# A change to a kernel

A Trainium2 kernel in raw Bass. Each change is traced through the code before it is run; then its result is given, and at the end why.

## The inputs

From the reference program:

~~~python
kernel_name = 'mk_xattn_ffn_d4_seqx_r8_2e6fd9'
~~~

The reference program's inputs, by name, type and shape:

~~~text
x: float32 [16, 128, 128]
ctx_1024: float32 [16, 128, 128]
mask_BxS2_bk0: bool [16, 128]
L0_xattn_wq: float32 [128, 128]
L0_xattn_bq: float32 [128]
L0_xattn_wk: float32 [128, 128]
L0_xattn_bk: float32 [128]
L0_xattn_wv: float32 [128, 128]
L0_xattn_bv: float32 [128]
L0_xattn_wo: float32 [128, 128]
L0_xattn_bo: float32 [128]
L0_ffn_w_r1: float32 [128, 32]
L0_ffn_b_r1: float32 [32]
L0_ffn_w_r2: float32 [32, 8]
L0_ffn_b_r2: float32 [8]
L0_ffn_w_h1: float32 [128, 32]
L0_ffn_b_h1: float32 [32]
L0_ffn_w_h2: float32 [32, 1]
L0_ffn_b_h2: float32 [1]
L0_ffn_expert_w1: float32 [8, 256, 64]
L0_ffn_expert_b1: float32 [8, 64]
L0_ffn_expert_w2: float32 [8, 64, 384]
L0_ffn_expert_b2: float32 [8, 384]
L0_ffn_w_s1: float32 [256, 64]
L0_ffn_b_s1: float32 [64]
L0_ffn_w_s2: float32 [64, 384]
L0_ffn_b_s2: float32 [384]
L0_ffn_shared_weight: float32 []
L0_ffn_w_f1: float32 [128, 256]
L0_ffn_b_f1: float32 [256]
L0_ffn_w_f2: float32 [256, 128]
L0_ffn_b_f2: float32 [128]
L0_ffn_integration_weight: float32 [128]
L0_ffn_mu: float32 [128]
L1_xattn_Wq: float32 [128, 128]
L1_xattn_bq: float32 [128]
L1_xattn_Wk: float32 [128, 128]
L1_xattn_bk: float32 [128]
L1_xattn_Wv: float32 [128, 128]
L1_xattn_bv: float32 [128]
L1_xattn_Wo: float32 [128, 128]
L1_xattn_bo: float32 [128]
L1_xattn_w1: float32 [64, 3]
L1_xattn_b1: float32 [64]
L1_xattn_w2: float32 [64, 64]
L1_xattn_b2: float32 [64]
L1_xattn_w3: float32 [1, 64]
L1_xattn_b3: float32 [1]
L1_ffn_router_w: float32 [128, 14]
L1_ffn_w1: float32 [14, 128, 256]
L1_ffn_b1: float32 [14, 256]
L1_ffn_w2: float32 [14, 256, 128]
L1_ffn_b2: float32 [14, 128]
L2_xattn_Wq1: float32 [128, 128]
L2_xattn_Wk1: float32 [128, 128]
L2_xattn_Wv1: float32 [128, 128]
L2_xattn_Wq2: float32 [128, 128]
L2_xattn_Wk2: float32 [128, 128]
L2_xattn_Wv2: float32 [128, 128]
L2_xattn_fc1_w: float32 [128, 128]
L2_xattn_fc1_b: float32 [128]
L2_xattn_fc2_w: float32 [128, 128]
L2_xattn_fc2_b: float32 [128]
L2_xattn_ln1_g: float32 [128]
L2_xattn_ln1_b: float32 [128]
L2_xattn_ln2_g: float32 [128]
L2_xattn_ln2_b: float32 [128]
L2_xattn_ln3_g: float32 [128]
L2_xattn_ln3_b: float32 [128]
L2_ffn_w_q: float32 [2048, 128]
L2_ffn_keys: float32 [8, 32, 2, 128]
L2_ffn_expert_down: float32 [1024, 128]
L2_ffn_expert_up: float32 [1024, 128]
L2_ffn_norm_w: float32 [128]
L3_xattn_Wq: float32 [128, 128]
L3_xattn_Wk: float32 [128, 128]
L3_xattn_Wv: float32 [128, 128]
L3_xattn_Wo: float32 [128, 128]
L3_xattn_bo: float32 [128]
L3_ffn_weight: float32 [128, 128]
L3_ffn_gate_w: float32 [8, 128]
L3_ffn_lora_U: float32 [8, 16, 128]
L3_ffn_lora_V: float32 [8, 128, 16]
~~~

## The kernel

This version passes the check below. Parts that the changes do not touch are left out, as marked.

~~~python
import concourse.bass as bass
from concourse import mybir
from contextlib import ExitStack, contextmanager
import math
F32 = mybir.dt.float32
BF16 = mybir.dt.bfloat16
U8 = mybir.dt.uint8
U32 = mybir.dt.uint32
ALU = mybir.AluOpType
ACT = mybir.ActivationFunctionType
AX = mybir.AxisListType
B, S, D = 16, 128, 128
NH, HD = 16, 8
P = 128
T = 2
# ... lines 16 to 26 left out
NCH = B * S // CH
@contextmanager
def cleared_semaphores(nc):
    taken = []
    def new_semaphore(name):
        taken.append(nc.alloc_semaphore(name=name))
# ... lines 33 to 38 left out
        self.place = {}
# ... lines 40 to 63 left out
class Chain:
    def __init__(self, eng, sem, per_pass):
        self.eng, self.sem, self.per_pass = eng, sem, per_pass
        self.i, self.n = 0, 0
    def begin(self, i):
        self.i, self.n = i, 0
    def __call__(self, ins):
        self.n += 1
        ins.then_inc(self.sem, 1)
        self.eng.wait_ge(self.sem, self.i * self.per_pass + self.n)
    def end(self):
        assert self.n == self.per_pass, (self.n, self.per_pass)
def layernorm(nc, m, tag, rms_gain=None):
    x, xnT, identity = m["x"], m["xnT"], m["identity"]
    with cleared_semaphores(nc) as new_semaphore, ExitStack() as ctx:
        def sb(name, shape):
            return ctx.enter_context(nc.sbuf_tensor(f"{tag}_{name}", shape, F32))
        def sem(name):
            return new_semaphore(f"{tag}_{name}")
# ... lines 83 to 90 left out
        pool_step = sem("pool_step")
# ... lines 92 to 153 left out
    x, xnT, ctxT, identity = m["x"], m["xnT"], m["ctxT"], m["identity"]
    PAIRS, KINDS, AHEAD = 2, 4, 5
    with cleared_semaphores(nc) as new_semaphore, ExitStack() as ctx:
        def sb(name, shape):
            return ctx.enter_context(nc.sbuf_tensor(f"{tag}_{name}", shape, F32))
        def ps(name, shape):
            return ctx.enter_context(nc.psum_tensor(f"{tag}_{name}", shape, F32))
        def sem(name):
            return new_semaphore(f"{tag}_{name}")
# ... lines 163 to 183 left out
        o_flipped, flat_stored, out_made, added = sem("o_flipped"), sem("flat_stored"), sem("out_made"), sem("added")
# ... lines 185 to 268 left out
            def flip(b):
                pe.wait_ge(max_taken, 2 * b + 2)
                if b >= 2:
                    pe.wait_ge(v_stored, b - 1)
                if b == 0:
                    pe.wait_ge(stored, KINDS)
                nc.tensor.transpose(side_ps[:, 0, :], neg_max[b % 2][:, :], identity[:, :]).then_inc(max_flipped, 1)
            def weigh(c):
                pe.wait_ge(past_kept if causal else exp_done, 2 * c + 2)
                pe.wait_ge(v_stored, c + 1)
                if c >= 2:
                    pe.wait_ge(added, c - 1)
                for t in range(T):
                    for j in range(J):
                        for g in range(G):
                            ins = mm(o_ps[c % 2][32 * g:32 * g + 32, t, :],
                                     v[c % 2][:, G * t + g, j:j + 2, :].rearrange("p a c -> p (a c)"),
                                     probs[c % 2][:, g, j, t, :], start=(j == 0), stop=(j == J - 1))
                ins.then_inc(pv_done, 1)
            def turn(c):
                pe.wait_ge(o_stored, c + 1)
                for t in range(T):
                    ins = nc.tensor.transpose(o_ps[c % 2][:, T + t, :], o[:, t, :], identity[:, :])
                ins.then_inc(o_turned, 1)
# ... lines 293 to 301 left out
            def project_out(c):
                pe.wait_ge(flat_stored, c + 1)
                mm(o_ps[c % 2][:, 1, :], o_flat[:, :], w["wo"][:, :], start=True, stop=True).then_inc(out_made, 1)
# ... lines 305 to 400 left out
            def add(c):
                dve.wait_ge(bo_added, c // 4 + 1)
                dve.wait_ge(out_made, c + 1)
                V.tensor_tensor(x[:, c, :], x[:, c, :], o_ps[c % 2][:, 1, :], ALU.add).then_inc(added, 1)
# ... lines 405 to 421 left out
        def sb(name, shape):
            m[name] = ctx.enter_context(nc.sbuf_tensor(f"{tag}_{name}", shape, F32))
# ... lines 424 to 434 left out
    x, xnT, ctxT, identity = m["x"], m["xnT"], m["ctxT"], m["identity"]
# ... lines 436 to 438 left out
        def sb(name, shape):
            return ctx.enter_context(nc.sbuf_tensor(f"{tag}_{name}", shape, F32))
        def ps(name, shape):
            return ctx.enter_context(nc.psum_tensor(f"{tag}_{name}", shape, F32))
        def sem(name):
            return new_semaphore(f"{tag}_{name}")
# ... lines 445 to 447 left out
        sums = sb("sums", [P, S])
# ... lines 449 to 455 left out
        summed, sums_stored, sums_turned, sums_kept = sem("summed"), sem("sums_stored"), sem("sums_turned"), sem("sums_kept")
# ... lines 457 to 523 left out
            def flip(b):
                pe.wait_ge(max_taken, 2 * b + 2)
                if b:
                    pe.wait_ge(q_shifted, b)
                else:
                    pe.wait_ge(stored, KINDS)
                nc.tensor.transpose(side_ps[:, 0, :], neg_max[b % 2][:, :], identity[:, :]).then_inc(max_flipped, 1)
# ... lines 531 to 541 left out
            def turn(c):
                pe.wait_ge(sums_stored, c + 1)
                nc.tensor.transpose(sums_ps[c % 2][:, 1, :], sums[:, :], identity[:, :]).then_inc(sums_turned, 1)
# ... lines 545 to 627 left out
        def sb(name, shape):
            return ctx.enter_context(nc.sbuf_tensor(f"{tag}_{name}", shape, F32))
        def ps(name, shape):
            return ctx.enter_context(nc.psum_tensor(f"{tag}_{name}", shape, F32))
# ... lines 632 to 637 left out
        own = sb("own", [P, B, T, HT])
# ... lines 639 to 642 left out
        sums_made, means_made = new_semaphore(f"{tag}_sums_made"), new_semaphore(f"{tag}_means_made")
# ... lines 644 to 707 left out
def attend_tempered(nc, m, w, tag, meanwhile):
    x, ctxT, identity, q_all, k_heads = m["x"], m["ctxT"], m["identity"], m["q_all"], m["k_heads"]
    with cleared_semaphores(nc) as new_semaphore, ExitStack() as ctx:
        def sb(name, shape):
            return ctx.enter_context(nc.sbuf_tensor(f"{tag}_{name}", shape, F32))
        def ps(name, shape):
            return ctx.enter_context(nc.psum_tensor(f"{tag}_{name}", shape, F32))
        def sem(name):
            return new_semaphore(f"{tag}_{name}")
# ... lines 717 to 724 left out
        scored, exp_done = sem("scored"), sem("exp_done")
        v_projected, v_stored, pv_done, o_stored = sem("v_projected"), sem("v_stored"), sem("pv_done"), sem("o_stored")
        o_turned, step, o_scaled = sem("o_turned"), sem("step"), sem("o_scaled")
        o_flipped, flat_stored, out_made, added = sem("o_flipped"), sem("flat_stored"), sem("out_made"), sem("added")
# ... lines 729 to 777 left out
            def turn(c):
                pe.wait_ge(o_stored, c + 1)
                for t in range(T):
                    ins = nc.tensor.transpose(o_ps[c % 2][:, T + t, :], o[:, t, :], identity[:, :])
                ins.then_inc(o_turned, 1)
# ... lines 783 to 786 left out
            def project_out(c):
                pe.wait_ge(flat_stored, c + 1)
                mm(o_ps[c % 2][:, 1, :], o_flat[:, :], w["wo"][:, :], start=True, stop=True).then_inc(out_made, 1)
# ... lines 790 to 852 left out
            def add(c):
                dve.wait_ge(bo_added, c // 4 + 1)
                dve.wait_ge(out_made, c + 1)
                V.tensor_tensor(x[:, c, :], x[:, c, :], o_ps[c % 2][:, 1, :], ALU.add).then_inc(added, 1)
# ... lines 857 to 870 left out
def refine_experts(nc, m, w, tag, meanwhile):
    E, HID, PAIRS, PARTS, ITERS, DT = 8, 64, 4, 3, 2, 0.1
# ... lines 873 to 875 left out
    x, xnT, identity = m["x"], m["xnT"], m["identity"]
    layernorm(nc, m, tag + "_ln")
    with cleared_semaphores(nc) as new_semaphore, ExitStack() as ctx:
        def sb(name, shape, dt=F32):
            return ctx.enter_context(nc.sbuf_tensor(f"{tag}_{name}", shape, dt))
        def sem(name):
            return new_semaphore(f"{tag}_{name}")
        def ps(name):
            return ctx.enter_context(nc.psum_tensor(f"{tag}_{name}", [P, CH], F32))
        route = sb("route", [33, CH])
        logits = sb("logits", [P, 4, E])
        best = sb("best", [P, 4, 8])
# ... lines 888 to 903 left out
        soft, push, keep = sb("soft", [P, CH]), sb("push", [P, CH]), sb("keep", [P, CH])
        moved = sb("moved", [P, CH])
        v_new, move, part = sb("v_new", [P, CH]), sb("move", [P, CH]), sb("part", [P, CH])
# ... lines 907 to 933 left out
        act_step, dve_step = sem("act_step"), sem("dve_step")
# ... lines 935 to 953 left out
        def _(pe):
            def mm(out, lhs, rhs, start=True, stop=True):
                return nc.tensor.matmul(out, lhs, rhs, start=start, stop=stop)
            def hide(i, it, layers, features):
                for n in range(0, len(layers), 2):
                    both = layers[n:n + 2]
# ... lines 960 to 1114 left out
        def _(dve):
# ... lines 1116 to 1133 left out
            with dve.Fori(0, NCH) as i:
# ... lines 1135 to 1236 left out
                xs = x[:, bass.ds(i * 4, 4), :]
# ... lines 1238 to 1240 left out
def top1_experts(nc, m, w, tag, meanwhile):
    E, FT = 14, 2
    NT = E * FT
    RING = 4
    x, xnT, identity = m["x"], m["xnT"], m["identity"]
    layernorm(nc, m, tag + "_ln")
    with cleared_semaphores(nc) as new_semaphore, ExitStack() as ctx:
        def sb(name, shape, dt=F32):
            return ctx.enter_context(nc.sbuf_tensor(f"{tag}_{name}", shape, dt))
        def sem(name):
            return new_semaphore(f"{tag}_{name}")
        def ps(name):
            return ctx.enter_context(nc.psum_tensor(f"{tag}_{name}", [P, CH], F32))
# ... lines 1254 to 1258 left out
        best, best_at, at = sb("best", [P, 4, 8]), sb("best_at", [P, 4, 8], U32), sb("at", [P, 4])
# ... lines 1260 to 1273 left out
        dve_step, act_step = sem("dve_step"), sem("act_step")
# ... lines 1275 to 1282 left out
        def _(pe):
# ... lines 1284 to 1288 left out
            with pe.Fori(0, NCH) as i:
# ... lines 1290 to 1295 left out
                def first(n):
# ... lines 1297 to 1306 left out
                def second(n):
# ... lines 1308 to 1334 left out
        def _(act):
            A = nc.scalar
# ... lines 1337 to 1357 left out
        def _(dve):
# ... lines 1359 to 1362 left out
            with dve.Fori(0, NCH) as i:
# ... lines 1364 to 1393 left out
                for q in range(4):
                    xb = x[:, i * 4 + q, :]
# ... lines 1396 to 1399 left out
def gated_lora(nc, m, w, tag, meanwhile):
    E, R = 8, 16
    x, xnT, identity = m["x"], m["xnT"], m["identity"]
    layernorm(nc, m, tag + "_ln")
    with cleared_semaphores(nc) as new_semaphore, ExitStack() as ctx:
        def sb(name, shape):
            return ctx.enter_context(nc.sbuf_tensor(f"{tag}_{name}", shape, F32))
        def ps(name, shape):
            return ctx.enter_context(nc.psum_tensor(f"{tag}_{name}_ps", shape, F32))
# ... lines 1409 to 1413 left out
        flip_ps, out_ps = ps("flip", [P, 4, S]), [ps(f"out{k}", [P, 4, S]) for k in range(2)]
        gated, projected, below_made, exps_made, step = \
            [new_semaphore(f"{tag}_{n}") for n in ("gated", "projected", "below_made", "exps_made", "step")]
        low_made, flipped, flip_stored, out_made, added = \
            [new_semaphore(f"{tag}_{n}") for n in ("low_made", "flipped", "flip_stored", "out_made", "added")]
# ... lines 1419 to 1423 left out
        def _(pe):
# ... lines 1425 to 1432 left out
            for i in range(NCH):
# ... lines 1434 to 1440 left out
                if i >= 2:
                    pe.wait_ge(added, i - 1)
# ... lines 1443 to 1447 left out
                ins.then_inc(out_made, 1)
        @block.scalar
        def _(act):
            act.wait_ge(below_made, 1)
            nc.scalar.activation(exps[:, :, :], below[:, :, :], ACT.Exp).then_inc(exps_made, 1)
            for i in range(NCH):
                act.wait_ge(flipped, i + 1)
                nc.scalar.copy(low_t[i][:, :, :], flip_ps[:, :, :]).then_inc(flip_stored, 1)
        @block.vector
        def _(dve):
            V = nc.vector
            chain = Chain(dve, step, 0)
            def add(i):
                dve.wait_ge(out_made, i + 1)
                xs = x[:, 4 * i:4 * i + 4, :]
                V.tensor_tensor(xs, xs, out_ps[i % 2][:, :, :], ALU.add).then_inc(added, 1)
# ... lines 1464 to 1467 left out
            V.tensor_tensor(below[:, :, :], gate_ps[:, :, 0:E], each_gate(neg_top), ALU.add).then_inc(below_made, 1)
# ... lines 1469 to 1472 left out
            for i in range(NCH):
                dve.wait_ge(projected, i + 1)
                V.tensor_tensor(low[i].rearrange("p q e r -> p (q e) r"),
                                low_ps[i].rearrange("p q (e r) -> p (q e) r", r=R),
                                gate[:, 4 * i:4 * i + 4, :].rearrange("p q e -> p (q e)").unsqueeze(2)
                                .broadcast_to([P, 4 * E, R]), ALU.mult).then_inc(low_made, 1)
# ... lines 1479 to 1482 left out
def two_attentions(nc, m, w, tag, meanwhile):
    x, xnT, ctxT, identity = m["x"], m["xnT"], m["ctxT"], m["identity"]
    layernorm(nc, m, tag + "_ln")
    with cleared_semaphores(nc) as new_semaphore, ExitStack() as ctx:
# ... lines 1487 to 1492 left out
        def stream(n):
            st = Stream()
            def sb(name, shape):
                return ctx.enter_context(nc.sbuf_tensor(f"{tag}_{name}{n}_sb", shape, F32))
            def sem(name):
                return new_semaphore(f"{tag}_{name}{n}")
# ... lines 1499 to 1509 left out
            st.hid = sb("hid", Q4)
# ... lines 1511 to 1515 left out
            st.stage_made, st.dve_step = sem("stage_made"), sem("dve_step")
# ... lines 1517 to 1532 left out
        def _(pe):
            def each(st, name, i, products):
                st.banks.wait_free(pe, name, i)
                for out, lhs, rhs in products:
                    ins = nc.tensor.matmul(out, lhs, rhs, start=True, stop=True)
                st.banks.fill(ins, name)
            def flip(st, name, i, source):
                st.banks.wait_free(pe, name, i)
                for q in range(4):
                    ins = nc.tensor.transpose(st.banks.bank(name)[:, q, :], source[:, q, :], identity[:, :])
                st.banks.fill(ins, name)
# ... lines 1544 to 1551 left out
            for st in streams:
                for s in st.banks.freed:
                    pe.sem_inc(s, 1)
            with pe.Fori(0, PASSES) as i:
# ... lines 1556 to 1558 left out
                for a in range(2):
# ... lines 1560 to 1573 left out
                    for st in streams:
                        st.banks.wait_freed(pe, f"flip{a}", i)
# ... lines 1576 to 1584 left out
                for st in streams:
                    st.banks.wait_freed(pe, "hid", i)
                    each(st, "fc", i, [(st.banks.bank("fc")[:, q, :], st.hid[:, q, :], w["fc2_w"][:, :]) for q in range(4)])
        @block.scalar
        def _(act):
            A = nc.scalar
# ... lines 1591 to 1593 left out
            with act.Fori(0, PASSES) as i:
                for st in streams:
                    A.copy(st.xc[:, :, :], xnT[:, bass.ds(i * 8 + st.first, 4), :])
                    A.copy(st.ctx_c[:, :, :], ctxT[:, bass.ds(i * 8 + st.first, 4), :]).then_inc(st.inputs_set, 1)
# ... lines 1598 to 1613 left out
                for st in streams:
                    st.banks.wait_filled(act, "hid", i)
# ... lines 1616 to 1618 left out
        def _(dve):
# ... lines 1620 to 1622 left out
            def wide(row):
                return row[:, :].unsqueeze(1).broadcast_to(Q4)
            def norm(st, i, n, out):
# ... lines 1626 to 1642 left out
                V.tensor_tensor(out[:, :, :], z[:, :, :], wide(w[f"ln{n + 1}_b"]), ALU.add).then_inc(st.stage_made, 1)
                dve.wait_ge(st.stage_made, i * 3 + n + 1)
            def steps(st, i):
# ... lines 1646 to 1686 left out
                chain(V.tensor_tensor(z[:, :, :], y[:, :, :], wide(w["fc2_b"]), ALU.add))
                yield from norm(st, i, 2, y)
                xs = x[:, bass.ds(i * 8 + st.first, 4), :]
                chain(V.tensor_tensor(xs, xs, y[:, :, :], ALU.add))
                chain.end()
            with dve.Fori(0, PASSES) as i:
                turns = [steps(st, i) for st in streams]
# ... lines 1694 to 1897 stand in the diff
    return np.ascontiguousarray(bits.astype(np.uint16)).view(np.float32)
def _layout(a):
    import numpy as np
    f = np.float32
    out = {}
    p = np.arange(P)
    out["identity"] = np.eye(P, dtype=f)
    out["ident_bf"] = bf16(np.eye(P))
    neg = np.where(p[None, :] > p[:, None], NEG, 0.0)
    out["future_bf"] = bf16(np.broadcast_to(neg[:, None], (P, 4, P)))
    out["past_bf"] = bf16(np.broadcast_to(neg.T[:, None], (P, 4, P)))
# ... lines 1909 to 1918 left out
    def heads(w):
# ... lines 1920 to 1945 left out
    out["l1_bkj"] = np.where(parity[:, :, None] > 0, out["l1_bk"][:, None, :], 0).reshape(P, J * T)
    out["l3_bk"] = np.where(parity[:, :, None] > 0, out["l3_bk"][:, None, :], 0).reshape(P, J * T)
    full = MASKED / SCORE_SCALE
    of_max, of_mask = (p % 16 >= ROW_MAX) & (p % 16 < ROW_MASK), p % 16 == ROW_MASK
    out["l0_mask_mult"] = np.where(parity > 0, np.where(of_max, 0, np.where(of_mask, full, 1))[:, None], 0).astype(f)
    out["l0_mask_add"] = np.where(parity > 0, np.where(of_max, 1, np.where(of_mask, -full, 0))[:, None], 0).astype(f)
    out["l1_w1"] = a["L1_xattn_w1"].T
    out["l1_b1"] = a["L1_xattn_b1"][:, None]
    out["l1_w2"] = np.concatenate([a["L1_xattn_w2"].T, np.zeros((64, 64), f)], axis=1)
    out["l1_b2"] = a["L1_xattn_b2"][:, None]
    out["l1_w3"] = np.broadcast_to(a["L1_xattn_w3"].T, (64, P))
# ... lines 1957 to 1963 stand in the diff
    return tag if tag in GROUPS else "common"
def pack(arrays):
    import numpy as np
    packed, where, width = {}, {}, {}
    for name, v in arrays.items():
        if v.dtype != np.float32 or name in ALONE:
            packed[name] = np.ascontiguousarray(v)
            continue
        g = group_of(name)
        flat = np.zeros((P, v[0].size), np.float32)
        flat[:v.shape[0]] = v.reshape(v.shape[0], -1)
        where[name] = (g, width.get(g, 0), v.shape)
        width[g] = width.get(g, 0) + flat.shape[1]
        packed.setdefault(g, []).append(flat)
    return {n: np.concatenate(v, axis=1) if isinstance(v, list) else v for n, v in packed.items()}, where
def _layout_ffn(a, out):
# ... lines 1980 to 1983 left out
    E = 8
# ... lines 1985 to 1987 left out
    rows = np.arange(4)[:, None] * 2 + p[None, :] // 64
# ... lines 1989 to 2029 left out
    out["l3f_down"] = a["L3_ffn_lora_U"].reshape(P, P).T
    out["l3f_up"] = a["L3_ffn_lora_V"].transpose(0, 2, 1).reshape(P, P)
    out["iota128"] = np.broadcast_to(np.arange(P, dtype=f), (P, P))
    out["future_f32"] = np.where(p[None, :] > p[:, None], NEG, 0.0).astype(f)
    for n in ("Wq1", "Wk1", "Wv1", "Wq2", "Wk2", "Wv2", "fc1_w", "fc2_w"):
        out["l2_" + n] = a["L2_xattn_" + n]
    out["l2_fc1_b"] = a["L2_xattn_fc1_b"][:, None]
    for n in ("fc2_b", "ln1_g", "ln1_b", "ln2_g", "ln2_b", "ln3_g", "ln3_b"):
        out["l2_" + n] = np.broadcast_to(a["L2_xattn_" + n], (P, P))
# ... lines 2039 to 2048 stand in the diff
        for n, d in dram.items():
            if n in IN_PLACE_OF:
                continue
            shape = list(d.shape)
            for late, early in IN_PLACE_OF.items():
                if n == early:
                    shape[1] = max(shape[1], dram[late].shape[1])
            group[n] = ctx.enter_context(nc.sbuf_tensor(n + "_in", shape, d.dtype))
        for late, early in IN_PLACE_OF.items():
            group[late] = group[early]
        for n, d in dram.items():
            loaded[n] = ctx.enter_context(nc.semaphore(n + "_loaded"))
            if n not in GROUPS and n != "common":
                m[n] = group[n]
        by_group = {g: {} for g in GROUPS + ("common",)}
        for name, (g, first, shape) in where.items():
            size = 1
            for s in shape[1:]:
                size *= s
            ap = group[g][0:shape[0], first:first + size]
            if name.endswith("_bf"):
                ap, shape = ap.bitcast(BF16), shape[:-1] + (2 * shape[-1],)
            if len(shape) > 2:
                axes = "abcd"[:len(shape) - 1]
                ap = ap.rearrange(f"p ({' '.join(axes)}) -> p {' '.join(axes)}", **dict(zip(axes, shape[1:])))
            if g == "common":
# ... lines 2075 to 2080 stand in the diff
            for n in names:
                index = (slice(None), slice(0, dram[n].shape[1])) + tuple(slice(None) for _ in dram[n].shape[2:])
                partitions = slice(0, dram[n].shape[0])
                sp.dma_start(group[n][(partitions,) + index[1:]], dram[n]).then_inc(loaded[n], 16)
        def wait(sp, *names):
            for n in names:
                sp.wait_ge(loaded[n], 16)
        with nc.Block() as block:
            @block.sync
            def _(sp):
                load(sp, "x", "common", "l0", "ctxT", *[n for n in m if n in dram and n not in ALONE])
                wait(sp, "x", "common")
                wait(sp, "l0", "ctxT", *[n for n in m if n in dram and n not in ALONE])
                load(sp, "l0f", "l1", "l1f", "l2", "l3f")
        run = [
            ("l0_xattn", cross_attention, "l0", dict(masked_keys=True), lambda sp: wait(sp, "l0f")),
# ... lines 2097 to 2103 stand in the diff
        ]
        if layers != LAYERS:
            first = [r[2] for r in run if r[0] == layers[0]][0]
            with nc.Block() as block:
                @block.sync
                def _(sp):
                    if first in IN_PLACE_OF:
                        wait(sp, IN_PLACE_OF[first])
                        load(sp, first)
                    wait(sp, first)
# ... lines 2114 to 2116 left out
        with nc.Block() as block:
            @block.sync
            def _(sp):
                sp.dma_start(out, m["x"][:, :, :]).then_inc(stored, 16)
                sp.wait_ge(stored, 16)
def kernel(**inputs):
# ... lines 2123 to 2127 left out
    dram = {n: nc.dram_tensor(f"in_{n}", list(v.shape), mybir.dt.from_np(v.dtype), kind="ExternalInput").ap()
# ... lines 2129 to 2133 left out
~~~

## The check

Each version is built for the chip and then run in the instruction-level simulator with its race detector on. The run must end, and the outputs must be finite and agree with the reference within bounds. A version can fail by a data race, a semaphore race, a deadlock, NaN or inf, wrong values, a read of memory that it has not written, or a refusal by the build. The simulator fills memory that was never written with NaN and refuses most reads of bytes that still belong to an earlier tile.

## Change 1, to the kernel above

~~~diff
--- before.py
+++ after.py
@@ -1694,204 +1694,318 @@
                 while turns:
                     turns = [t for t in turns if next(t, "ended") != "ended"]
 def product_keys(nc, m, w, tag, meanwhile):
-    H, K, DK = 8, 32, 128
-    E = K * K
-    ET = E // P
+    H, K, GB, TERMS = 8, 32, 4, 4
+    KK = K // GB
+    FAR = 1.0e30
     x, xnT, identity = m["x"], m["xnT"], m["identity"]
     layernorm(nc, m, tag + "_ln", rms_gain=w["norm_w"])
     with cleared_semaphores(nc) as new_semaphore, ExitStack() as ctx:
-        def sb(name, shape, dt=F32):
-            return ctx.enter_context(nc.sbuf_tensor(f"{tag}_{name}_sb", shape, dt))
+        def sb(name, shape):
+            return ctx.enter_context(nc.sbuf_tensor(f"{tag}_{name}_sb", shape, F32))
         def sem(name):
             return new_semaphore(f"{tag}_{name}")
         def ps(name, shape):
             return ctx.enter_context(nc.psum_tensor(f"{tag}_{name}", shape, F32))
-        RING = 4
-        fold = sb("fold", [P, H, 2, K])
-        xb = sb("xb", [P, S])
-        sim = [sb(f"sim{r}", [P, H, 2, K]) for r in range(2)]
-        top = sb("top", [P, H, 2, 8])
-        pairs = sb("pairs", [P, H, 8, 8])
-        best = sb("best", [P, H, 8])
-        least = [sb(f"least{r}", [P, H]) for r in range(2)]
-        sums = [sb(f"sums{k}", [P, K, K]) for k in range(RING)]
-        kept = [sb(f"kept{k}", [P, E]) for k in range(RING)]
-        hid, given = sb("hid", [P, ET, S]), sb("given", [P, ET, S])
-        sim_ps, hid_ps, given_ps, out_ps = ps("sim_ps", [P, 512]), ps("hid_ps", [P, ET, S]), ps("given_ps", [P, ET, S]), \
-            ps("out_ps", [P, 512])
-        fold_made, fold_stored, xb_set, scored, sim_stored, sums_made, kept_made, kept_flipped = [
-            sem(n) for n in ("fold_made", "fold_stored", "xb_set", "scored", "sim_stored", "sums_made", "kept_made",
-                             "kept_flipped")]
-        hid_made, hid_stored, given_made, out_made, added, least_made = [
-            sem(n) for n in ("hid_made", "hid_stored", "given_made", "out_made", "added", "least_made")]
-        dve_step = sem("dve_step")
+        spare, taken = m["spare"], [0]
+        def carve(shape):
+            axes = "abcd"[:len(shape)]
+            size = math.prod(shape)
+            part = spare[:, taken[0]:taken[0] + size]
+            taken[0] += size
+            return part.rearrange(f"p ({' '.join(axes)}) -> p {' '.join(axes)}", **dict(zip(axes, shape)))
+        factors = sb("factors", [P, 2, GB, H, TERMS * K])
+        left_t, right_t = sb("left_t", [P, K, S]), sb("right_t", [P, K, S])
+        hid = sb("hid", [P, K, GB, K])
+        fold = carve([H, 2, K])
+        above = carve([2, H, 2 * K])
+        others = [carve([H, K]) for r in range(2)]
+        second_sim = [sb(f"second_sim{r}", [P, H, K]) for r in range(2)]
+        top = [carve([H, 2, 8]) for r in range(2)]
+        pairs, best, least = carve([H, 28]), carve([H, 8]), [carve([H, 1]) for r in range(2)]
+        out_t = carve([GB, S])
+        sim_ps = [ps(f"sim_ps{r}", [P, H, 2, K]) for r in range(2)]
+        turn_ps = [ps(f"turn_ps{r}", [P, 4, S]) for r in range(2)]
+        given_ps = ps("given_ps", [P, 4, 512])
+        fold_stored, sim_made, parts_made, factors_made, factors_turned = [
+            sem(n) for n in ("fold_stored", "sim_made", "parts_made", "factors_made", "factors_turned")]
+        turn_filled, turn_freed = [sem(f"turn_filled{k}") for k in range(2)], [sem(f"turn_freed{k}") for k in range(2)]
+        factors_stored, hid_stored, given_made, weighted = [
+            sem(n) for n in ("factors_stored", "hid_stored", "given_made", "weighted")]
+        half_stored, sums_made, above_made = [sem(n) for n in ("half_stored", "sums_made", "above_made")]
+        out_made, out_stored, dve_step, pool_step = [sem(n) for n in ("out_made", "out_stored", "dve_step", "pool_step")]
+        uses = [("fold", 0, 0)] + [("hid", 0, c) for c in range(KK)]
+        for g in range(NCH):
+            uses += [("left", g, c) for c in range(KK)] + [("right", g, c) for c in range(KK)]
+            if g:
+                uses += [("out", g - 1, 0)] + [("hid", g, c) for c in range(KK)]
+        uses += [("out", NCH - 1, 0)]
+        place = {use: n for n, use in enumerate(uses)}
         block = ctx.enter_context(nc.Block())
+        def both(q, left, right, width):
+            whole = factors[:, :, :, :, :]
+            size = GB * H * TERMS * K
+            return bass.AP(whole.tensor, whole.offset + q * H * TERMS * K + left,
+                           [[2 * size, P], [size + right - left, 2], [TERMS * K, H], [1, width]])
+        def turn_bank(use):
+            return turn_ps[place[use] % 2]
+        def wait_turn_free(pe, use):
+            n = place[use]
+            if n >= 2:
+                pe.wait_ge(turn_freed[n % 2], n // 2)
+        def turn_fill(ins, use):
+            ins.then_inc(turn_filled[place[use] % 2], 1)
+        def wait_turn_filled(eng, use):
+            n = place[use]
+            eng.wait_ge(turn_filled[n % 2], n // 2 + 1)
+        def turn_free(ins, use):
+            ins.then_inc(turn_freed[place[use] % 2], 1)
         @block.sync
         def _(sp):
             meanwhile(sp)
         @block.tensor
         def _(pe):
             mm = nc.tensor.matmul
+            def score(b):
+                if b == 0:
+                    pe.wait_ge(fold_stored, 1)
+                if b >= 2:
+                    pe.wait_ge(parts_made, b - 1)
+                mm(sim_ps[b % 2][:, :, :, :], xnT[:, b, :], fold[:, :, :, :], start=True, stop=True).then_inc(sim_made, 1)
+            def hide(g):
+                for c in range(KK):
+                    use = ("hid", g, c)
+                    wait_turn_free(pe, use)
+                    for k in range(4):
+                        for q in range(4):
+                            rows = slice(K * q, K * q + K)
+                            ins = mm(turn_bank(use)[rows, k, :], w["down"][:, 4 * c + k, :],
+                                     xnT[:, GB * g:GB * g + GB, rows], start=True, stop=True)
+                    turn_fill(ins, use)
+            def turn(g):
+                pe.wait_ge(factors_made, GB * g + GB)
+                for side, name in enumerate(("left", "right")):
+                    for c in range(KK):
+                        use = (name, g, c)
+                        wait_turn_free(pe, use)
+                        for k in range(4):
+                            source = factors[:, side].rearrange("p g h (f k) -> p (g h f) k", k=K)[:, :, 4 * c + k]
+                            ins = nc.tensor.transpose(turn_bank(use)[:, k, :], source, identity[:, :])
+                        turn_fill(ins, use)
+                pe.sem_inc(factors_turned, 1)
+            def give(g, q):
+                n = GB * g + q
+                if q == 0:
+                    pe.wait_ge(factors_stored, 2 * KK * (g + 1))
+                    if g:
+                        pe.wait_ge(out_stored, g)
+                if q >= 2:
+                    pe.wait_ge(weighted, n - 1)
+                rows = slice(K * q, K * q + K)
+                given = given_ps[:, 2 * (q % 2):2 * (q % 2) + 2, :].rearrange("p a (t k) -> p (a t) k", k=K)
+                for t in range(K):
+                    for u in range(4):
+                        token = K * u + t
+                        ins = mm(given[K * u:K * u + K, t, :], left_t[rows, :, token], right_t[rows, :, token],
+                                 start=True, stop=True)
+                ins.then_inc(given_made, 1)
+            def project_out(g):
+                pe.wait_ge(weighted, GB * g + GB)
+                for k in range(K):
+                    for u in range(4):
+                        rows = slice(K * u, K * u + K)
+                        ins = mm(given_ps[:, u, 0:S], w["up"][rows, k, :], hid[rows, k, :, :],
+                                 start=(k == 0), stop=(k == K - 1))
+                ins.then_inc(out_made, 1)
+            def finish(g):
+                use = ("out", g, 0)
+                pe.wait_ge(out_stored, g + 1)
+                wait_turn_free(pe, use)
+                for q in range(GB):
+                    ins = nc.tensor.transpose(turn_bank(use)[:, q, :], out_t[:, q, :], identity[:, :])
+                turn_fill(ins, use)
             for h in range(H):
                 for j in range(2):
-                    ins = mm(sim_ps[:, (2 * h + j) * K:(2 * h + j) * K + K], w["w_q"][:, 2 * h + j, :],
-                             w["keys"][:, 2 * h + j, :], start=True, stop=True)
-            ins.then_inc(fold_made, 1)
-            pe.wait_ge(fold_stored, 1)
-            pe.sem_inc(kept_flipped, RING)
-            pe.sem_inc(added, 1)
-            def score(b):
-                pe.wait_ge(xb_set, b + 1)
-                pe.wait_ge(sim_stored, b)
-                mm(sim_ps[:, :], xb[:, :], fold[:, :, :, :], start=True, stop=True).then_inc(scored, 1)
-            def hide(b):
-                for e in range(ET):
-                    ins = mm(hid_ps[:, e, :], w["down"][:, e, :], xnT[:, b, :], start=True, stop=True)
-                ins.then_inc(hid_made, 1)
-            def flip(b, h):
-                pe.wait_ge(kept_made, b * H + h + 1 + RING)
-                for e in range(ET):
-                    ins = mm(given_ps[:, e, :], kept[h % RING][:, P * e:P * e + P], identity[:, :],
-                             start=(h == 0 and e % 4 == 0), stop=(h == H - 1), skip_group_check=True)
-                ins.then_inc(kept_flipped, 1)
-            def batch(b, last=False):
-                for h in range(H):
-                    flip(b, h)
-                    if h == 0 and not last:
-                        score(b + 1)
-                if not last:
-                    pe.wait_ge(hid_stored, b + 1)
-                    hide(b + 1)
-                pe.wait_ge(given_made, b + 1)
-                pe.wait_ge(added, b + 1)
-                for e in range(ET):
-                    ins = mm(out_ps[:, 0:D], given[:, e, :], w["up"][:, e, :], start=(e == 0), stop=(e == ET - 1))
-                ins.then_inc(out_made, 1)
-            pe.wait_ge(xb_set, 1)
-            mm(sim_ps[:, :], xb[:, :], fold[:, :, :, :], start=True, stop=True).then_inc(scored, 1)
+                    ins = mm(turn_bank(("fold", 0, 0)).rearrange("p a s -> p (a s)")[:, (2 * h + j) * K:(2 * h + j) * K + K],
+                             w["w_q"][:, 2 * h + j, :], w["keys"][:, 2 * h + j, :], start=True, stop=True)
+            turn_fill(ins, ("fold", 0, 0))
+            score(0)
+            score(1)
             hide(0)
-            with pe.Fori(0, B - 1) as b:
-                batch(b)
-            batch(B - 1, last=True)
+            score(2)
+            score(3)
+            for g in range(NCH):
+                if g < NCH - 1:
+                    score(GB * g + 4)
+                    score(GB * g + 5)
+                turn(g)
+                if g:
+                    finish(g - 1)
+                    hide(g)
+                give(g, 0)
+                if g < NCH - 1:
+                    score(GB * g + 6)
+                give(g, 1)
+                if g < NCH - 1:
+                    score(GB * g + 7)
+                give(g, 2)
+                give(g, 3)
+                project_out(g)
+            finish(NCH - 1)
         @block.scalar
         def _(act):
             A = nc.scalar
-            def gelu(b, first=False):
-                act.wait_ge(hid_made, b + 1)
-                if not first:
-                    act.wait_ge(given_made, b)
-                for k in range(2):
-                    ins = A.activation(hid[:, 4 * k:4 * k + 4, :], hid_ps[:, 4 * k:4 * k + 4, :], ACT.Gelu)
-                ins.then_inc(hid_stored, 1)
-            A.copy(xb[:, :], xnT[:, 0, :]).then_inc(xb_set, 1)
-            act.wait_ge(fold_made, 1)
-            A.copy(fold[:, :, :, :].rearrange("p h j k -> p (h j k)"), sim_ps[:, :]).then_inc(fold_stored, 1)
-            def store_scores(b, r):
-                act.wait_ge(scored, b + 1)
-                A.copy(sim[r][:, :, :, :].rearrange("p h j k -> p (h j k)"), sim_ps[:, :]).then_inc(sim_stored, 1)
-            def prepare(b, r):
-                act.wait_ge(scored, b)
-                A.copy(xb[:, :], xnT[:, b, :]).then_inc(xb_set, 1)
-                store_scores(b, r)
-                gelu(b)
-            store_scores(0, 0)
-            gelu(0, first=True)
-            with act.Fori(0, B // 2 - 1) as i:
-                for r in (1, 0):
-                    prepare(i * 2 + (1 if r else 2), r)
-            prepare(B - 1, 1)
+            def gelu(g):
+                for c in range(KK):
+                    use = ("hid", g, c)
+                    wait_turn_filled(act, use)
+                    act_out = hid[:, 4 * c:4 * c + 4, :, :].rearrange("p k g t -> p k (g t)")
+                    turn_free(A.activation(act_out, turn_bank(use)[:, :, :], ACT.Gelu), use)
+                act.wait_ge(turn_freed[place[("hid", g, KK - 1)] % 2], place[("hid", g, KK - 1)] // 2 + 1)
+                act.wait_ge(turn_freed[place[("hid", g, KK - 2)] % 2], place[("hid", g, KK - 2)] // 2 + 1)
+                act.sem_inc(hid_stored, 1)
+            def store_factors(g):
+                for name, out in (("left", left_t), ("right", right_t)):
+                    for c in range(KK):
+                        use = (name, g, c)
+                        wait_turn_filled(act, use)
+                        turn_free(A.copy(out[:, 4 * c:4 * c + 4, :], turn_bank(use)[:, :, :]), use)
+                for c in (KK - 2, KK - 1):
+                    n = place[("right", g, c)]
+                    act.wait_ge(turn_freed[n % 2], n // 2 + 1)
+                act.sem_inc(factors_stored, 2 * KK)
+            def store_half(b):
+                act.wait_ge(sim_made, b + 1)
+                if b >= 2:
+                    act.wait_ge(sums_made, b - 1)
+                A.copy(second_sim[b % 2][:, :, :], sim_ps[b % 2][:, :, 1, :]).then_inc(half_stored, 1)
+            def store_out(g):
+                act.wait_ge(out_made, g + 1)
+                if g:
+                    act.wait_ge(turn_filled[place[("out", g - 1, 0)] % 2], place[("out", g - 1, 0)] // 2 + 1)
+                A.copy(out_t.rearrange("p g (u t) -> p u g t", u=4),
+                       given_ps[:, :, 0:S].rearrange("p u (g t) -> p u g t", g=GB)).then_inc(out_stored, 1)
+            use = ("fold", 0, 0)
+            wait_turn_filled(act, use)
+            turn_free(A.copy(fold.rearrange("p h j k -> p (h j k)"), turn_bank(use).rearrange("p a s -> p (a s)")), use)
+            act.wait_ge(turn_freed[0], 1)
+            act.sem_inc(fold_stored, 1)
+            store_half(0)
+            store_half(1)
+            gelu(0)
+            store_half(2)
+            store_half(3)
+            for g in range(NCH):
+                more = g < NCH - 1
+                if more:
+                    store_half(GB * g + 4)
+                    store_half(GB * g + 5)
+                store_factors(g)
+                if g:
+                    gelu(g)
+                if more:
+                    store_half(GB * g + 6)
+                    store_half(GB * g + 7)
+                store_out(g)
         @block.gpsimd
         def _(pool):
-            pool.sem_inc(sums_made, RING)
-            with pool.Fori(0, B // 2) as i:
-                for r in range(2):
-                    b = i * 2 + r
-                    for h in range(H):
-                        if h == 0:
-                            pool.wait_ge(sim_stored, b + 1)
-                        pool.wait_ge(kept_made, b * H + h + 1)
-                        nc.gpsimd.tensor_tensor(sums[h % RING][:, :, :],
-                                                sim[r][:, h, 0, :].unsqueeze(2).broadcast_to([P, K, K]),
-                                                sim[r][:, h, 1, :].unsqueeze(1).broadcast_to([P, K, K]), ALU.add) \
-                            .then_inc(sums_made, 1)
+            TT = nc.gpsimd.tensor_tensor
+            own = Chain(pool, pool_step, 0)
+            def wide(a):
+                return a.unsqueeze(2).broadcast_to([P, H, 2, K])
+            def each(a):
+                return a.unsqueeze(3).broadcast_to([P, H, 2, K])
+            for b in range(B):
+                r, q = b % 2, b % GB
+                summed, hot, second = both(q, 2 * K, 0, 2 * K), both(q, 0, 2 * K, K), both(q, K, 3 * K, K)
+                pool.wait_ge(parts_made, b + 1)
+                TT(factors[:, 1, q, :, 0:2 * K].rearrange("p h (f k) -> p h f k", k=K),
+                   wide(second_sim[r][:, :, :]), each(top[r][:, :, 0, 0:2]), ALU.add)
+                TT(factors[:, 0, q, :, 2 * K:4 * K].rearrange("p h (f k) -> p h f k", k=K),
+                   wide(others[r][:, :, :]), each(top[r][:, :, 1, 0:2]), ALU.add).then_inc(sums_made, 1)
+                own(TT(second, second, hot, ALU.subtract))
+                pool.wait_ge(above_made, b + 1)
+                TT(summed, summed, above[:, :, :, :], ALU.mult).then_inc(factors_made, 1)
         @block.vector
         def _(dve):
             V = nc.vector
-            chain = Chain(dve, dve_step, 4)
-            LEAD = 3
-            dve.sem_inc(kept_made, RING)
-            def await_scores(b, r):
-                dve.wait_ge(sim_stored, b + 1)
-                V.memset(least[r][:, :], 0.0)
-            def halves_best(r, heads):
-                for h in heads:
+            own = Chain(dve, dve_step, 0)
+            def tops(b):
+                r = b % 2
+                dve.wait_ge(half_stored, b + 1)
+                if b >= 2:
+                    dve.wait_ge(factors_made, b - 1)
+                for h in range(H):
                     for j in range(2):
-                        ins = V.max(top[:, h, j, :], sim[r][:, h, j, :])
-                return ins
-            def pair_sums():
-                return V.tensor_tensor(pairs[:, :, :, :], top[:, :, 0, :].unsqueeze(3).broadcast_to([P, H, 8, 8]),
-                                       top[:, :, 1, :].unsqueeze(2).broadcast_to([P, H, 8, 8]), ALU.add)
-            def pairs_best(r):
-                V.memset(least[r][:, :], 0.0)
+                        ins = V.max(top[r][:, h, j, :], sim_ps[r][:, h, j, :])
+                own(ins)
+            def threshold(b):
+                r = b % 2
+                V.tensor_tensor(pairs[:, :, 0:16].rearrange("p h (a c) -> p h a c", a=2),
+                                top[r][:, :, 0, 0:2].unsqueeze(3).broadcast_to([P, H, 2, 8]),
+                                top[r][:, :, 1, :].unsqueeze(2).broadcast_to([P, H, 2, 8]), ALU.add)
+                own(V.tensor_tensor(pairs[:, :, 16:28].rearrange("p h (a c) -> p h a c", a=6),
+                                    top[r][:, :, 0, 2:8].unsqueeze(3).broadcast_to([P, H, 6, 2]),
+                                    top[r][:, :, 1, 0:2].unsqueeze(2).broadcast_to([P, H, 6, 2]), ALU.add))
                 for h in range(H):
-                    ins = V.max(best[:, h, :], pairs[:, h, :, :])
-                return ins
-            def threshold(r):
-                return V.tensor_scalar(least[r][:, :], best[:, :, 7], 0.0, None, ALU.max)
-            def keep(b, r, h):
-                k = h % RING
-                dve.wait_ge(sums_made, b * H + h + 1 + RING)
-                dve.wait_ge(kept_flipped, b * H + h + 1)
-                flat = sums[k][:, :, :].rearrange("p a c -> p (a c)")
-                V.scalar_tensor_tensor(kept[k][:, :], flat, least[r][:, h:h + 1], flat, ALU.is_ge, ALU.mult) \
-                    .then_inc(kept_made, 1)
-            def give(b):
-                dve.wait_ge(hid_stored, b + 1)
-                dve.wait_ge(kept_flipped, b * H + H + RING)
-                for k in range(2):
-                    s = slice(4 * k, 4 * k + 4)
-                    ins = V.tensor_tensor(given[:, s, :], hid[:, s, :], given_ps[:, s, :], ALU.mult)
-                ins.then_inc(given_made, 1)
-            def add(b):
-                dve.wait_ge(out_made, b + 1)
-                V.tensor_tensor(x[:, b, :], x[:, b, :], out_ps[:, 0:D], ALU.add).then_inc(added, 1)
-            def batch(b, r):
-                await_scores(b + 1, 1 - r)
-                ins = halves_best(1 - r, range(H))
-                ins.then_inc(dve_step, 1)
-                keep(b, r, 3)
-                dve.wait_ge(dve_step, (b + 1) * 4 + 1)
-                pair_sums().then_inc(dve_step, 1)
-                keep(b, r, 4)
-                dve.wait_ge(dve_step, (b + 1) * 4 + 2)
-                pairs_best(1 - r).then_inc(dve_step, 1)
-                keep(b, r, 5)
-                dve.wait_ge(dve_step, (b + 1) * 4 + 3)
-                threshold(1 - r).then_inc(dve_step, 1)
-                for h in range(6, H):
-                    keep(b, r, h)
-                give(b)
-                dve.wait_ge(dve_step, (b + 1) * 4 + 4)
-                for h in range(LEAD):
-                    keep(b + 1, 1 - r, h)
-                add(b)
-            await_scores(0, 0)
-            chain.begin(0)
-            chain(halves_best(0, range(H)))
-            chain(pair_sums())
-            chain(pairs_best(0))
-            chain(threshold(0))
-            chain.end()
-            for h in range(LEAD):
-                keep(0, 0, h)
-            with dve.Fori(0, B // 2 - 1) as i:
-                for r in range(2):
-                    batch(i * 2 + r, r)
-            batch(B - 2, 0)
-            for h in range(LEAD, H):
-                keep(B - 1, 1, h)
-            give(B - 1)
-            add(B - 1)
+                    ins = V.max(best[:, h, :], pairs[:, h, :])
+                own(ins)
+                V.tensor_scalar(least[r][:, :, :], best[:, :, 7:8], 0.0, None, ALU.max)
+            def parts(b):
+                g, r = b // GB, b % 2
+                sim = sim_ps[r]
+                left, right = factors[:, 0, b % GB], factors[:, 1, b % GB]
+                if g:
+                    dve.wait_ge(factors_turned, g)
+                def wide(a):
+                    return a.unsqueeze(2).broadcast_to([P, H, 2, K])
+                def each(a):
+                    return a.unsqueeze(3).broadcast_to([P, H, 2, K])
+                for j, hot in ((1, right[:, :, 2 * K:4 * K]), (0, left[:, :, 0:2 * K])):
+                    ins = V.tensor_tensor(hot.rearrange("p h (f k) -> p h f k", k=K),
+                                          wide(sim[:, :, j, :]), each(top[r][:, :, j, 0:2]), ALU.is_ge)
+                own(ins)
+                V.scalar_tensor_tensor(others[r][:, :, :], left[:, :, K:2 * K], -FAR, sim[:, :, 0, :], ALU.mult, ALU.add) \
+                    .then_inc(parts_made, 1)
+            def compare(b):
+                dve.wait_ge(sums_made, b + 1)
+                if b:
+                    dve.wait_ge(factors_made, b)
+                V.tensor_tensor(above[:, :, :, :], both(b % GB, 2 * K, 0, 2 * K),
+                                least[b % 2][:, :, :].unsqueeze(1).broadcast_to([P, 2, H, 2 * K]), ALU.is_ge) \
+                    .then_inc(above_made, 1)
+            def weigh(g, q):
+                dve.wait_ge(hid_stored, g + 1)
+                dve.wait_ge(given_made, GB * g + q + 1)
+                given = given_ps[:, 2 * (q % 2):2 * (q % 2) + 2, :].rearrange("p a (t k) -> p k (a t)", k=K)
+                V.tensor_tensor(hid[:, :, q, :], hid[:, :, q, :], given, ALU.mult).then_inc(weighted, 1)
+            def add(g):
+                use = ("out", g, 0)
+                wait_turn_filled(dve, use)
+                xs = x[:, GB * g:GB * g + GB, :]
+                turn_free(V.tensor_tensor(xs, xs, turn_bank(use)[:, :, :], ALU.add), use)
+            for g in range(NCH):
+                for q in range(GB):
+                    b = GB * g + q
+                    tops(b)
+                    if b:
+                        compare(b - 1)
+                    if g and q == 2:
+                        weigh(g - 1, 0)
+                    if g and q == 3:
+                        weigh(g - 1, 3)
+                    threshold(b)
+                    if g >= 2 and q == 0:
+                        add(g - 2)
+                    if g and q == 2:
+                        weigh(g - 1, 1)
+                    parts(b)
+                    if g and q == 2:
+                        weigh(g - 1, 2)
+            compare(B - 1)
+            add(NCH - 2)
+            for q in range(GB):
+                weigh(NCH - 1, q)
+            add(NCH - 1)
 def bf16(constant):
     import numpy as np
     bits = np.ascontiguousarray(constant, np.float32).view(np.uint32) >> 16
@@ -1957,7 +2071,7 @@
     out["l1_b3"] = np.broadcast_to(a["L1_xattn_b3"][None], (P, 1))
     _layout_ffn(a, out)
     return pack(out)
-GROUPS = ("l0", "l0f", "l1", "l1f", "l2", "l2f", "l3", "l3f")
+GROUPS = ("l0", "l0f", "l1", "l1f", "l2", "l2f", "l2u", "l3", "l3f")
 ALONE = ("x", "ctxT")
 def group_of(name):
     tag = name.split("_")[0]
@@ -2039,10 +2153,10 @@
     out["l2f_norm_w"] = a["L2_ffn_norm_w"][:, None]
     out["l2f_w_q"] = a["L2_ffn_w_q"].reshape(16, P, P).transpose(1, 0, 2)
     out["l2f_keys"] = a["L2_ffn_keys"].transpose(3, 0, 2, 1).reshape(P, 16, 32)
-    out["l2f_down"] = a["L2_ffn_expert_down"].T.reshape(P, 8, P)
-    out["l2f_up"] = a["L2_ffn_expert_up"].reshape(8, P, P).transpose(1, 0, 2)
+    out["l2f_down"] = a["L2_ffn_expert_down"].T.reshape(P, 32, 32).transpose(0, 2, 1)
+    out["l2u_up"] = np.tile(a["L2_ffn_expert_up"].reshape(32, 32, P), (4, 1, 1))
 LAYERS = ("l0_xattn", "l0_ffn", "l1_xattn", "l1_ffn", "l2_xattn", "l2_ffn", "l3_xattn", "l3_ffn")
-IN_PLACE_OF = {"l2f": "l0f", "l3": "l0"}
+IN_PLACE_OF = {"l2f": "l0f", "l2u": "l1f", "l3": "l0"}
 def build(nc, dram, where, out, layers=LAYERS):
     with ExitStack() as ctx:
         m, group, loaded = {}, {}, {}
@@ -2075,6 +2189,8 @@
                 m[name] = ap
             else:
                 by_group[g][name[len(g) + 1:]] = ap
+        by_group["l2f"].update(by_group["l2u"])
+        m["spare"] = group["l1f"][:, dram["l2u"].shape[1]:]
         m["xnT"] = ctx.enter_context(nc.sbuf_tensor("xnT", [P, B, S], F32))
         stored = ctx.enter_context(nc.semaphore("stored"))
         def load(sp, *names):
@@ -2097,7 +2213,7 @@
             ("l0_ffn", refine_experts, "l0f", {}, lambda sp: (load(sp, "l3"), wait(sp, "l1"))),
             ("l1_xattn", tempered_attention, "l1", {}, lambda sp: (load(sp, "l2f"), wait(sp, "l1f"))),
             ("l1_ffn", top1_experts, "l1f", {}, lambda sp: wait(sp, "l2")),
-            ("l2_xattn", two_attentions, "l2", {}, lambda sp: wait(sp, "l2f")),
+            ("l2_xattn", two_attentions, "l2", {}, lambda sp: (load(sp, "l2u"), wait(sp, "l2f", "l2u"))),
             ("l2_ffn", product_keys, "l2f", {}, lambda sp: wait(sp, "l3")),
             ("l3_xattn", cross_attention, "l3", dict(causal=True), lambda sp: wait(sp, "l3f")),
             ("l3_ffn", gated_lora, "l3f", {}, lambda sp: None),
~~~

### Trace

1. Hunks in order.
- `product_keys` is rewritten. It drops `Fori`, `sums`, `kept`, `given`, and adds `factors`, `left_t`, `right_t`, `hid`, `second_sim`. It carves `fold`, `above`, `others`, `top`, `pairs`, `best`, `least`, `out_t` from `m["spare"]`. PSUM becomes `sim_ps` ×2, `turn_ps` ×2, `given_ps`. All semaphores are new; `turn_filled`/`turn_freed` count a static list `uses`.
- `GROUPS` gains `l2u`; `l2f_down` is relaid; `l2u_up` is tiled four times.
- `IN_PLACE_OF` puts `l2u` in `l1f`.
- `by_group["l2f"]` takes `up`; `spare` is the tail of `l1f`.
- `l2u` is loaded during l2_xattn.

2. PSUM space. `sim_ps` has 2×512 fp32 (2 banks), `turn_ps` 2 banks, `given_ps` [P,4,512] 4 banks: 8 of 8, each tensor on whole banks. It fits if nothing else is live there.

3. Spare. The carve takes 512+1024+512+256+224+64+16+512 = 3120 columns after l2u's 32·128 = 4096. The width of `l1f` is in omitted lines, so it cannot be summed. `load(sp, "l2u")` stands in l2_xattn's `meanwhile`, after top1_experts, the last printed user of l1f; `wait(sp, "l2f", "l2u")` covers the reader. Every carved buffer is written (fold by ACT, top by `V.max`, and so on) before it is read.

4. The hand-built AP `both`: size 4·8·128 = 4096, partition step 8192 equals the row. For summed (left 64, right 0) the side step is 4032, ending inside the row; for second it is 4096+64. All later dims stay in one partition. Legal.

5. Arithmetic. A pair in the top 8 has rank product at most 8, so one index is below 2: 2·8+6·2 = 28, matching `pairs`. Terms 0 and 1 are the one-hot left rows times second_sim+top. Terms 2 and 3 are `others`, with the first two pushed down by FAR, times right one-hots. The `least` comparison adds the same two floats as `pairs`. The row layout of hid (partition 32u+i, slot k,q,t) matches `given`'s `p k (a t)`. Values hold.

6. sim_ps reuse. `score(b)` waits `parts_made >= b-1`, i.e. parts(b-2). `tops(b-2)` had waited `half_stored`, so ACT's read of that bank is over too, and ACT and DVE do not read one bank together. Closed.

7. Banks under tiling. `give(g,q)` uses row tile q and column tiles u in banks 2(q%2)..; q and q+2 are separated by `pe.wait_ge(weighted, n - 1)`. q=0 and q=1 have separate banks. `project_out` gives each row tile u its own bank, after `weighted >= 4g+4`. `give(g,0)` waits `out_stored`. No two row tiles meet.

8. Deadlock? With g=0: score(4) needs parts_made 3, score(5) needs 4; turn(0) needs factors_made 4, hence compare(3), which DVE runs after tops(4) and before parts(4). ACT stores half 4 and 5 before store_factors(0). Parts(4) then waits factors_turned 1. Give(0,0), score(6), give(0,1), score(7) follow, while DVE at b=6 weighs 0, 1, 2 and at b=7 weighs 3. Middle, g=2: hide(2) eventually needs out(1) freed by add(1), which DVE runs at b=12 after compare(11), before the parts(12) wait; no cycle. Last: add(2) needs finish(2), after turn(3), needing compare(15), already run. Ends.

9. Pool and scratch reuse. `top[r]` is rewritten after `factors_made >= b-1`; `above` after `factors_made >= b`; `second_sim[r]` after `sums_made >= b-1`. `own` waits between Pool's subtract and the multiply. Closed by those waits.

10. Turn banks. Fills and frees alternate per bank, since fill n+2 waits free n, so ACT and DVE increments of `turn_freed` cannot be confused.

11. Bare increments. In `gelu`, `act.sem_inc(hid_stored, 1)` follows two `wait_ge(turn_freed...)`; in `store_factors` it is the same, and for the fold one such wait stands before it. What stands before the one on PE? `turn(g)` ends with `turn_fill(ins, use)` and then
`pe.sem_inc(factors_turned, 1)`,
with no wait on `turn_filled`. The last waits PE made were `wait_turn_free` for right chunks 6 and 7; these cover chunks 4 and 5. Chunks 6 and 7, eight transposes, may still be running. The Trainium skill's PSUM page says a sequencer instruction waits only for dispatch of earlier ones, so an increment there is no completion signal.

12. Who relies on it? `parts(b)` with `if g: dve.wait_ge(factors_turned, g)` then writes `right[:, :, 2K:4K]` of slot b%4. The last transposes read `factors[:, side]...[:, :, 4 * c + k]`, that is columns 28..31 of every (g,h,f), including slot 0, f=2,3: the same bytes parts(4) writes. Overlap is real.

13. Does another path order it? For g=2 and 3, DVE runs `add(g-2)` before parts at q=0; it waits on finish(g-2)'s fill, which PE issues after turn(g-1), and matmuls complete in order. That covers those groups. For g=1 the condition `g >= 2 and q == 0` is false. Parts(4)'s earlier waits are half_stored 5 (stored by ACT before store_factors(0)), sums_made 4 and factors_made 3, all upstream of the turn. Nothing ties parts(4) to the completion of right chunks 6 and 7 of turn(0). It is open.

14. Pool's writes to slot 0 at b=4 follow `parts_made >= 5`, so they inherit the same gap.

15. Weighing. Layout, banks, space and the waiting cycles trace clean, apart from the unseen l1f width. The unfenced `factors_turned` increment leaves PE's reads of `factors` unordered with DVE's writes at b=4. That ordering is missing on every schedule, so a race detector should report it. The remaining doubt is whether the builder's `sem_inc` carries some drain, which ACT's explicit waits argue against. Forecast: a data race on `factors`.

Verdict before the run: it fails with a data race (chance of passing: 30 in 100).

### Result

The version failed with a data race.

~~~text
RaceCondition: Single-core race (core 0)
WRITE(l2f_factors_sb) without proper synchronization with prior op READ(l2f_factors_sb) which is PE instruction #3573, but this WRITE is only synchronized with PE instructions through #3572.
Prior Instruction I-8332 :  PE Matmult wait:S[l2f_turn_freed1]>=11 out=[dt.float32@l2f_turn_ps1_set:[[512, 128], [1, 128]]] in=[dt.float32@common_in_set:[[3135, 128], [1, 128]], dt.float32@l2f_factors_sb_set+4120:[[8192, 128], [32, 128]]] start_tensor_calc=True stop_tensor_calc=True is_transpose=True tile_size=(128, 128) tile_position=(0, 0) 
Current Instruction I-12200 : DVE TensorTensor wait:S[l2f_factors_turned]>=1 out=[dt.float32@l2f_factors_sb_set+4160:[[8192, 128], [128, 8], [1, 64]]] in=[dt.float32@l2f_sim_ps0_set+32:[[512, 128], [64, 8], [0, 2], [1, 32]], dt.float32@l1f_in_set+6152:[[7338, 128], [16, 8], [1, 2], [0, 32]]] op=AluOpType.is_ge 
~~~

## Trying a fix

Step 11 already names the fault. The prior PE read, waiting `turn_freed1` >= 11, is use 23, right chunk 6; its columns 24 to 27 meet the DVE write at 4160. PE must await chunk 7's `turn_filled` before `pe.sem_inc(factors_turned, 1)`; transposes complete in order.

~~~diff
--- before.py
+++ after.py
@@ -1792,4 +1792,5 @@
                             ins = nc.tensor.transpose(turn_bank(use)[:, k, :], source, identity[:, :])
                         turn_fill(ins, use)
+                wait_turn_filled(pe, use)
                 pe.sem_inc(factors_turned, 1)
             def give(g, q):
~~~

After both loops `use` is the last right chunk, so the wait counts the fill on the final transpose and every earlier read of `factors` is finished by then. PE waits only for work it has already issued, so no new cycle arises, and no count changes. The message's row of 7338 leaves 3242 spare columns for 3120. A wrong value or another race, hidden until now, is the remaining risk; a pass is likely. Chance of passing: 86 in 100.

The patched version passed the check.

The run confirms that the wait closes the reported race, with no further fault under the check; the patched version was not run on a chip. The patch cures the fault. From g=1 on it gives up PE's issuing of later work before chunk 7's transposes finish; at g=0 `give(0, 0)` already waits for `factors_stored`. "PE must await chunk 7's `turn_filled`" is too strong: DVE could wait for that fill before `parts` writes.

## Why change 1 failed

An increment that PE's sequencer makes by itself shows that earlier transposes were dispatched, not that they finished; one attached to an engine instruction fires on its completion. Both rules are on the Trainium skill's PSUM page. Before the change, `flip` attached `kept_flipped` to its last matmul, and `keep` waited for that count before it wrote a `kept` buffer again. On a chip, the failing version's transpose inputs could be overwritten while still being read.

The trace in hindsight. The forecast was right. Step 11 decided it, and steps 12 and 13 showed overlapping bytes and no other path for g=1. Step 1 is false in a detail on which nothing later rests: `hid` is reshaped, not added, and the semaphore names `fold_stored`, `sums_made`, `hid_stored`, `given_made`, `out_made` and `dve_step` stood in the old version too. Step 12 cites columns 28..31, which are chunk 7's; step 11 had included chunk 6 as well.

The message settles two doubts: `sem_inc` carries no drain that the checker recognises, and the row of `l1f`, whose width step 3 could not see, has room for the carve.

Step 14's inherited Pool gap is closed in the patched version, since `parts_made` now follows, through `factors_turned`, PE's wait on the fill.

To carry over. When a standalone `sem_inc` on any engine is meant to signal that engine instructions have finished, whether their inputs are then overwritten or their outputs read, check that a wait or an explicit drain before it covers the last of them, or that the waiting engine is ordered behind them by another path, such as an increment attached to the last instruction.
